# Group norm, attention, residual convolutions and a bidirectional selective scan

A Trainium2 kernel in Tile, and a series of changes to it. Each change is traced through the code, then its result is given.

The kernel takes a batch of images through group normalisation, attention, residual convolutions and a two-direction selective scan, with channels on the 128 partitions. TensorE forms the products in one-bank PSUM tiles under the tags `s`, `a`, `z`, `y` and in a few tiles of other PSUM pools. ScalarE applies the activations and copies many sums out, and VectorE and GpSimd do the elementwise work and, on VectorE, the recurrence. Each stage is a Python generator, and one image's scan ticks are interleaved with another image's stages at the `yield` statements. The framework orders accesses by tracked dependencies and by the slots of each tag, and a second program with `safe` set exists for attention denominators outside a range.

## The inputs

The reference program's inputs, by name, type and shape:

~~~text
x: float32 [4, 128, 64, 64]
L0_conv_Wq: float32 [128, 128]
L0_conv_bq: float32 [128]
L0_conv_Wk: float32 [128, 128]
L0_conv_bk: float32 [128]
L0_conv_Wv: float32 [128, 128]
L0_conv_bv: float32 [128]
L1_conv_weightsxx: float32 [64, 64, 5]
L1_conv_weightsidentity: float32 [64, 64, 6]
L1_conv_XhatXhat: float32 [128, 128, 5, 5]
L1_conv_identity: float32 [128, 128, 1, 1]
L1_conv_indsxx: int32 [5, 5]
L1_conv_indsidentity: int32 [5, 5]
L2_conv_Wx: float32 [128, 128]
L2_conv_bx: float32 [128]
L2_conv_Wp: float32 [128, 128]
L2_conv_bp: float32 [128]
L2_conv_f_conv_w: float32 [64, 4]
L2_conv_f_conv_b: float32 [64]
L2_conv_f_Wd: float32 [64, 64]
L2_conv_f_bd: float32 [64]
L2_conv_f_WB: float32 [64, 64]
L2_conv_f_WC: float32 [64, 64]
L2_conv_f_Alog: float32 [64, 64]
L2_conv_f_D: float32 [64]
L2_conv_r_conv_w: float32 [64, 4]
L2_conv_r_conv_b: float32 [64]
L2_conv_r_Wd: float32 [64, 64]
L2_conv_r_bd: float32 [64]
L2_conv_r_WB: float32 [64, 64]
L2_conv_r_WC: float32 [64, 64]
L2_conv_r_Alog: float32 [64, 64]
L2_conv_r_D: float32 [64]
L3_conv_offset_w1: float32 [128, 128, 3, 3]
L3_conv_offset_b1: float32 [128]
L3_conv_offset_w2: float32 [18, 128, 1, 1]
L3_conv_offset_b2: float32 [18]
L3_conv_main_w: float32 [128, 128, 3, 3]
L3_conv_main_b: float32 [128]
~~~

## The kernel

This version passes the check below. Parts that the changes do not touch are left out, as marked.

~~~python
from contextlib import ExitStack
from itertools import chain
import concourse.bass as bass
import concourse.tile as tile
from concourse import mybir
from concourse._compat import with_exitstack
from concourse.masks import make_identity
F32 = mybir.dt.float32
I32 = mybir.dt.int32
AF = mybir.ActivationFunctionType
ALU = mybir.AluOpType
AX = mybir.AxisListType
PSUM = bass.MemoryType.PSUM
DRAM = bass.MemoryType.DRAM
P = 128
GROUPS = 32
GN_EPS = 1e-5
CH = 1024
MM = 512
HALF = P // 2
PAD = 2
Z_LOW, Z_HIGH = 1e-25, 1e25
PRODUCT, HOP, SLOT, PACE, ENDPACE, AHEAD = 0.86, 1.7, 0.7, 2.8, 1.5, 4
BQ, BK, BX, BP, CONVB, BD, DSKIP, MAINB, CONVW, ALOG = 0, 1, 2, 3, 4, 5, 6, 7, 8, 12
@with_exitstack
def conv_preact_kernel(
# ... lines 27 to 30 left out
    ssm: bass.AP,
    vecs: bass.AP,
    bv: bass.AP,
    wxx: bass.AP,
# ... lines 35 to 41 left out
):
    nc = tc.nc
    B, C, H, W = x.shape
    L = H * W
    NCH = L // CH
    NST = vecs.shape[1] - ALOG
    KC = 4
    SG, NI = 32, P // 32
    NTAP = xhat.shape[1]
    HP, WP = H + 2 * PAD, W + 2 * PAD
    NJT = L // P
    NM = L // MM
    TPM = MM // P
    RPM = MM // W
    scale = float(C) ** -0.5
    xf = x.rearrange("b c h w -> b c (h w)")
    of = out.rearrange("b c h w -> b c (h w)")
    const = ctx.enter_context(tc.tile_pool(name="const", bufs=1))
    small = ctx.enter_context(tc.tile_pool(name="small", bufs=2))
    dram = ctx.enter_context(tc.tile_pool(name="dram", bufs=2, space=DRAM))
    ps = ctx.enter_context(tc.tile_pool(name="ps", bufs=1, space=PSUM))
    pools, ready = {}, set()
    more = None
    def bank(tag, name):
        return pools.get(tag, ps).tile([P, MM], F32, tag=tag, name=name)
    vec = const.tile([P, ALOG + NST], F32, name="vec")
    nc.scalar.dma_start(vec, vecs)
    wv = const.tile([P, C], F32, name="wv")
    nc.scalar.dma_start(wv, mats[:, 2, :])
    lower = ExitStack()
    pools["big"] = lower.enter_context(tc.tile_pool(name="big", bufs=1))
    pools["bg"] = lower.enter_context(tc.tile_pool(name="bg", bufs=2))
    setup = ExitStack()
    early = setup.enter_context(tc.tile_pool(name="early", bufs=1))
    wm = early.tile([P, 4, C], F32, name="wm")
    nc.scalar.dma_start(wm, mats[:, :4, :])
    wback = const.tile([P, 2, C], F32, name="wback")
    nc.scalar.dma_start(wback[:, 0, :], mats[:, 4, :])
    nc.scalar.dma_start(wback[:HALF, 1, :], mats[HALF:, 4, :])
    nc.scalar.dma_start(wback[HALF:, 1, :], mats[:HALF, 4, :])
    ident = const.tile([P, P], F32, name="ident")
    make_identity(nc, ident)
    ones = const.tile([P, P], F32, name="ones")
    nc.gpsimd.memset(ones, 1.0)
    mhalf = const.tile([P, 1], F32, name="mhalf")
    nc.gpsimd.memset(mhalf, -0.5)
    gcols = const.tile([P, 2, 32], F32, name="gcols")
    nc.gpsimd.memset(gcols, 0.0)
    gsz = C // GROUPS
    def col(i):
        return vec[:, i : i + 1]
    ssm_sb = early.tile([P, 3, HALF], F32, name="ssm_sb")
    nc.scalar.dma_start(ssm_sb, ssm)
    bdiag = const.tile([P, 3, C], F32, name="bdiag")
    nc.gpsimd.memset(bdiag, 0.0)
    for d in range(2):
        r = slice(d * HALF, (d + 1) * HALF)
        nc.gpsimd.tensor_copy(bdiag[r, :, r], ssm_sb[r, :, :])
    NK, NQ = P // SG, NST // NI
    a_neg = const.tile([P, NK * NQ], F32, name="a_neg")
    every = early.tile([P, NK, NQ, NI], F32, name="every")
    for k in range(NK):
        rates = vecs[k * SG : (k + 1) * SG, ALOG : ALOG + NST].unsqueeze(1)
        nc.scalar.dma_start(
            every[:, k].rearrange("p q j -> p (q j)"),
            rates.to_broadcast([SG, NI, NST]),
        )
    sel = const.tile([P, SG], F32, name="sel")
    skip = const.tile([P, P], F32, name="skip")
    wqk = const.tile([P, C], F32, name="wqk")
    bqk = const.tile([P, 1], F32, name="bqk")
    bv_c = const.tile([P, 1], F32, name="bv_c")
    nc.scalar.dma_start(bv_c, bv.rearrange("o c -> c o"))
    with tc.tile_pool(name="qk", bufs=1) as tmp:
        wt = tmp.tile([P, 2, C], F32, name="wt")
        for m in range(2):
            pw = bank("sa"[m], f"pw{m}")[:, :C]
            nc.tensor.transpose(pw, wm[:, m, :], ident)
            nc.vector.tensor_copy(wt[:, m, :], pw)
        pw = bank("z", "pwqk")
        nc.tensor.matmul(pw[:, :C], wt[:, 0, :], wt[:, 1, :], start=True, stop=True)
        nc.vector.tensor_scalar(wqk, pw[:, :C], scale, None, ALU.mult)
        pw = bank("s", "pbqk")
        nc.tensor.matmul(pw[:, 0:1], wt[:, 1, :], col(BQ), start=True, stop=True)
        nc.vector.tensor_scalar(bqk, pw[:, 0:1], scale, None, ALU.mult)
    zall = const.tile([P, B * NJT], F32, name="zall")
    zsel = const.tile([P, 1], F32, name="zsel")
    nc.vector.tensor_reduce(zsel, ident[:, 0:P:32], AX.X, ALU.add)
    wtap = const.tile([P, KC, C], F32, name="wtap")
    edge = const.tile([P, KC - 1], F32, name="edge")
    cbias = small.tile([P, 1], F32, tag="cbias", bufs=1, name="cbias")
    hbias = const.tile([P, 1], F32, name="hbias")
    def scan_constants():
        for k in range(KC):
            ptap = bank("z", f"ptap{k}")[:, :C]
            nc.tensor.matmul(
                ptap, col(CONVW + k).to_broadcast([P, P]), ident, start=True, stop=True
            )
            yield HOP
            nc.vector.tensor_tensor(wtap[:, k, :], wm[:, 3, :], ptap, ALU.mult)
        for t in range(KC - 1):
            nc.vector.tensor_reduce(
                edge[:, t : t + 1], vec[:, CONVW : CONVW + KC - 1 - t], AX.X, ALU.add
            )
        nc.vector.tensor_tensor(cbias, edge[:, 0:1], col(CONVW + KC - 1), ALU.add)
        nc.vector.scalar_tensor_tensor(cbias, cbias, col(BX), col(CONVB), ALU.mult, ALU.add)
        nc.vector.tensor_scalar(edge, edge, col(BX), -1.0, ALU.mult, ALU.mult)
        nc.vector.tensor_scalar(hbias, cbias, 0.5, None, ALU.mult)
        yield HOP
        mine = early.tile([P, NI], F32, name="mine")
        nc.vector.tensor_reduce(
            mine, ident.rearrange("p (s i) -> p i s", i=NI), AX.X, ALU.add
        )
        rates = every.rearrange("p k q i -> p (k q) i")
        mine = mine.unsqueeze(1).to_broadcast([P, NK * NQ, NI])
        nc.vector.tensor_tensor(rates, rates, mine, ALU.mult)
        nc.vector.tensor_reduce(a_neg, rates, AX.X, ALU.add)
        yield HOP
        nc.scalar.activation(a_neg, a_neg, AF.Exp)
        nc.vector.tensor_reduce(
            sel, ident.rearrange("p (s i) -> p s i", i=NI), AX.X, ALU.add
        )
        nc.vector.tensor_scalar(skip, ident, col(DSKIP), None, ALU.mult)
        yield HOP
        nc.vector.tensor_scalar(a_neg, a_neg, -1.0, None, ALU.mult)
        yield HOP
    SUM12, SUM34, HSUM, HDIF = 5, 6, 7, 8
    LSUM, LDIF = 9, 12
    cs = const.tile([P, 15, C], F32, name="cs")
    m3 = cs[:, : main_w.shape[1], :]
    kept = dram.tile([P, NTAP, C], F32, tag="kept", bufs=1, name="kept")
    kept_sums = dram.tile([P, 10, C], F32, tag="kept_s", bufs=1, name="kept_sums")
    def build_conv_weights(tmp, cw):
        taps5 = cw
        xx_sb = tmp.tile([P, NTAP, C], F32, name="xx_sb")
        nc.sync.dma_start(xx_sb, xhat)
        id_sb = tmp.tile([P, C], F32, name="id_sb")
        nc.sync.dma_start(id_sb, identity)
        picked = tmp.tile([P, 2, NTAP, C // 2], F32, name="picked")
        for n, (which, table, inds) in enumerate((("xx", wxx, indsxx), ("id", wid, indsid))):
            nr, oc = table.shape[1], table.shape[2]
            acc = picked[:, n]
            one = cw.rearrange("p k c -> p (k c)")[:, : NTAP * oc]
            one = one.rearrange("p (k o) -> p k o", o=oc)
            tab = tmp.tile([P, nr, oc], F32, name=f"tab{which}")
            nc.sync.dma_start(tab, table)
            ii = tmp.tile([P, NTAP], I32, name=f"ii{which}")
            nc.sync.dma_start(ii, inds.to_broadcast([P, NTAP]))
            fi = tmp.tile([P, NTAP], F32, name=f"fi{which}")
            nc.vector.tensor_copy(fi, ii)
            ng = tmp.tile([P, NTAP], F32, name=f"ng{which}")
# ... lines 193 to 195 left out
            for r in range(nr):
                hit = tmp.tile([P, NTAP], F32, name=f"hit{which}{r}")
# ... lines 198 to 207 left out
            def every(ap):
                return ap.rearrange("p k (o t) -> p k o t", t=2)[:, :NTAP, :, t]
# ... lines 210 to 222 left out
    ASIZE, VSIZE = HP * (W + PAD) + PAD, (H + 2) * (W + 2) + PAD
    def large(n, name):
        return pools["big"].tile([P, ASIZE], F32, tag=f"A{n % 2}", name=name)
    shared = {}
    def exchange(b):
        if b not in shared:
            shared[b] = shared.get(b - 1)
            if shared[b] is None:
                shared[b] = pools["big"].tile([P, L], F32, tag="xt", name="exchange")
        return shared[b]
    NRING = 8
    gn_work = const.tile([P, 2, 2 * 32], F32, name="gn_work")
    gn_sums = const.tile([P, 2, 32 // gsz], F32, name="gn_sums")
    def stats_tile(name):
        return small.tile([P, NM, 6], F32, tag=f"gn_st{name[0]}", name=f"st_{name}")
    class Sums:
        def __init__(self, name):
            self.sums = small.tile([P, 2, NM], F32, tag=f"gn_su{name[0]}", name=f"su_{name}")
            self.away = small.tile([P, 1], F32, tag=f"gn_aw{name[0]}", name=f"aw_{name}")
            self.begun = False
        def sum(self, i):
            return self.sums[:, 0, i : i + 1]
        def squares(self, i, x, pixel):
            if not self.begun:
                nc.scalar.activation(self.away, pixel, AF.Identity, scale=-1.0)
                self.begun = True
            out = junk if len(x.shape) == 2 else junk.rearrange("p (h w) -> p h w", w=W)
            nc.scalar.activation(
                out, x, AF.Square, bias=self.away, accum_out=self.sums[:, 1, i : i + 1]
            )
        def aggregate(self):
            total = gn_sums[:, 0, 0:2]
            nc.vector.tensor_reduce(total, self.sums, AX.X, ALU.add)
            nc.vector.tensor_scalar(gcols[:, :, 0], total, 1.0 / L, None, ALU.mult)
            nc.vector.tensor_tensor(self.away, gcols[:, 0, 0:1], self.away, ALU.add)
            nc.vector.scalar_tensor_tensor(
                gcols[:, 1, 0:1], self.away, self.away, gcols[:, 1, 0:1], ALU.mult, ALU.subtract
            )
    junk = const.tile([P, MM], mybir.dt.bfloat16, name="junk")
    def group_norm(st, name):
        def tile(tag, *shape):
            return small.tile([P, *shape], F32, tag=f"gn_{tag}", name=f"{tag}_{name}")
# ... lines 265 to 295 left out
    def normalise(dst, src, gn):
        nc.scalar.activation(dst, src, AF.Identity, scale=gn[0], bias=gn[1])
    def attention_start(b, xn):
# ... lines 299 to 305 left out
        v = pools["big"].tile([P, VSIZE], F32, tag="V", name=f"v_{b}")
        v = v[:, : NJT * C].rearrange("p (j c) -> p j c", c=C)
        pvs = {}
        def piece(i):
            cut = bass.ts(i, L // 4)
            normalise(xn[:, cut], xn[:, cut], gn)
        def keys(i):
            tag = "saz"[i % 3] if b == 0 else "s" if i < 3 else ("s", "s2")[i % 2]
            pvs[i] = bank(tag, f"pv_{b}_{i}").rearrange("p (t c) -> p t c", c=C)
            for t in range(TPM):
                nc.tensor.matmul(
                    pvs[i][:, t, :], xn[:, bass.ts(i * TPM + t, P)], wv, start=True, stop=True
                )
        def take(i):
            nc.scalar.copy(v[:, i * TPM : (i + 1) * TPM, :], pvs.pop(i))
        piece(0)
# ... lines 322 to 335 left out
    def attention(b, xs, xn, v, st, safe, loads):
# ... lines 337 to 339 left out
        N = NM * NJT
        def after(u, n, f, *args):
            later.setdefault(u + n, []).append((f, args))
        def queries(blk):
            pr = bank("s", f"pr_{b}_{blk}")
            nc.tensor.matmul(pr, wqk, xn[:, bass.ts(blk, MM)], start=True, stop=True)
            rq[blk] = pools["bg"].tile([P, MM], F32, tag="r", name=f"r_{b}_{blk}")
            nc.scalar.activation(rq[blk], pr, AF.Identity, bias=bqk)
        def row_max(blk):
            part = small.tile([P, TPM, NM], F32, tag="part", name=f"part_{b}_{blk}")
# ... lines 350 to 357 left out
            m = small.tile([P, TPM], F32, tag="rmax", name=f"rmax_{b}_{blk}")
# ... lines 359 to 361 left out
            mb[blk] = pools["bg"].tile([P, MM], F32, tag="w", bufs=4, name=f"mb_{b}_{blk}")
            nc.scalar.copy(mb[blk], pb)
        def spread(dst, cols):
            for t in range(TPM):
                nc.tensor.matmul(
                    dst[:, bass.ts(t, P)], cols[:, t : t + 1].to_broadcast([P, P]), ident,
                    start=True, stop=True,
                )
# ... lines 370 to 379 left out
        def values(u):
            blk, j = divmod(u, NJT)
            if j == 0:
                acc[blk] = bank("a", f"acc_{b}_{blk}")
            nc.tensor.matmul(
                acc[blk], v[:, j, :], ring[:, u % NRING, :], start=j == 0, stop=j == NJT - 1
            )
        due = []
        def sums_due(u):
            beside = "collected" in ready
            ready.discard("collected")
            if due and due[0][1] <= u and (beside or u >= due[0][2]):
                sums(due.pop(0)[0])
                return PRODUCT
            return 0.0
# ... lines 395 to 407 left out
        def side_sums(u):
            blk, j = divmod(u, NJT)
            eng, e = (nc.vector, nc.gpsimd)[j % 2], "dp"[j % 2]
            if j < 2:
                sides[blk, e] = fill.tile([P, MM], F32, tag=f"side{e}", name=f"side{e}_{blk}")
# ... lines 413 to 416 left out
        def evict_sums(blk):
            zs = None
            if not fill:
                zs = pools["bg"].tile([P, MM], F32, tag="zs", bufs=1, name=f"zs_{b}_{blk}")
                nc.scalar.copy(zs, zp.pop(blk))
            state[blk] = None, zs
        def evict(blk):
            raw = pools["bg"].tile([P, MM], F32, tag="raw", bufs=1, name=f"raw_{b}_{blk}")
            nc.scalar.copy(raw, acc.pop(blk))
            state[blk] = raw, state[blk][1]
# ... lines 427 to 439 left out
        def invert(blk):
            raw, pz = state[blk]
            z = zall[:, b * NJT + blk * TPM : b * NJT + (blk + 1) * TPM]
            nc.vector.tensor_copy(z, pz[:, :TPM])
            zr = small.tile([P, TPM], F32, tag="zr", name=f"zr_{b}_{blk}")
            nc.vector.reciprocal(zr, z)
            state[blk] = raw, zr
        def widen_out(blk):
            raw, zr = state[blk]
            pb = bank("z", f"pzb_{b}_{blk}")
            spread(pb, zr)
            state[blk] = raw, pb
# ... lines 452 to 462 left out
        HELD = 4
# ... lines 464 to 499 left out
        def taps_to(n):
            k = MM // C
            to = ring[:, n, :].rearrange("p (k c) -> p k c", c=C)
            part = kept[:, n * k : min((n + 1) * k, NTAP), :]
            if not fill and part.shape[1]:
                nc.sync.dma_start(to[:, : part.shape[1], :], part)
# ... lines 506 to 533 left out
    def conv(b, xs, tag, st, weights, k, finish, name, residual=False):
# ... lines 535 to 537 left out
        xp = pools["big"].tile([P, size], F32, tag=tag, name=f"xp{name}_{b}")
# ... lines 539 to 545 left out
        def piece(i):
            h0, h1 = i * H // 4, (i + 1) * H // 4
            normalise(xp[:, pad + h0 : pad + h1, pad : pad + W], xh[:, h0:h1, :], gn)
# ... lines 549 to 574 left out
    def last_weights():
        half, above = cs[:, LSUM : LSUM + 3, :], cs[:, LDIF : LDIF + 3, :]
        nc.vector.tensor_tensor(half, m3[:, 0:3, :], m3[:, 6:9, :], ALU.add)
        nc.vector.tensor_scalar(half, half, 0.5, None, ALU.mult)
        nc.vector.scalar_tensor_tensor(above, m3[:, 3:6, :], -0.5, half, ALU.mult, ALU.add)
        nc.vector.scalar_tensor_tensor(half, m3[:, 3:6, :], 0.5, half, ALU.mult, ALU.add)
    def conv_last(b, xs, st, finish):
        CK = CH // W // 2
        xp = pools["big"].tile([P, VSIZE], F32, tag="V", name=f"xpl_{b}")
# ... lines 584 to 587 left out
        xh = xs.rearrange("p (h w) -> p h w", w=W)
        def flat(t):
            return t.rearrange("p (h w) -> p h w", w=W)
        def piece(c):
            h0, h1 = 2 * CK * c + (c > 0), min(2 * CK * (c + 1) + 1, H)
            normalise(rows[:, 1 + h0 : 1 + h1, :], xh[:, h0:h1, :], gn)
        combined = {}
        def combine(c):
# ... lines 596 to 600 left out
            ):
                two = pools["hc"].tile([P, CH], F32, tag="hc", name=f"cb_{b}_{c}_{len(made)}")
# ... lines 603 to 606 left out
        def banks_of(c):
            if c % 2:
                return [bank(tag, f"pl{tag}_{b}_{c}") for tag in "sazy"]
            two = [
                pools["wide"].tile([P, CH], F32, tag="da", bufs=2, name=f"pl{n}_{b}_{c}")
                for n in range(2)
            ]
            return [t[:, bass.ts(h, MM)] for t in two for h in range(2)]
        def products(acc, view, w):
            for n, dx in enumerate((1, 0, 2)):
                to = slice(max(1 - dx, 0), W - max(dx - 1, 0))
# ... lines 618 to 621 left out
                )
        def part(c, y):
            return xs[:, bass.ts(c, CH)].rearrange("p (h t w) -> p h t w", t=2, w=W)[:, :, y, :]
        piece(0)
# ... lines 626 to 628 left out
        for c in range(NCH):
# ... lines 630 to 638 left out
            ts_ = pools["bg"].tile([P, MM], F32, tag="w", bufs=4, name=f"t_{b}_{c}")
# ... lines 640 to 661 left out
    def conv_pairs(b, xs, tag, st, st2, lean):
        NP, CK = H // 2, CH // W // 2
        WQ = W + PAD
# ... lines 665 to 671 left out
        diffs = pools["big"].tile([P, VSIZE], F32, tag="V", name=f"df_{b}")
        nc.gpsimd.memset(diffs[:, 2 * (NP + 1) * WQ :], 0.0)
        def by_rows(t, n):
            return [t[:, o : o + n * WQ].rearrange("p (h w) -> p h w", w=WQ) for o in (0, PAD)]
        def piece(i):
            h0, h1 = i * H // 4, (i + 1) * H // 4
            normalise(rows[:, PAD + h0 : PAD + h1, PAD:], xh[:, h0:h1, :], gn)
        def odd(j, n):
            nc.gpsimd.tensor_tensor(
                diffs[:, j * WQ : (j + n) * WQ].rearrange("p (h w) -> p h w", w=WQ),
                rows[:, 2 * j + 1 : 2 * (j + n) : 2, :], rows[:, 2 * j + 2 : 2 * (j + n) + 1 : 2, :],
                ALU.subtract,
            )
        def even(j, n):
            at = (NP + j) * WQ
            nc.gpsimd.tensor_tensor(
                diffs[:, at : at + n * WQ].rearrange("p (h w) -> p h w", w=WQ),
                rows[:, 2 * j + 1 : 2 * (j + n) : 2, :], rows[:, 2 * j : 2 * (j + n) - 1 : 2, :],
                ALU.subtract,
            )
        wide = pools.get("fill") if not lean else None
        if wide:
            NC = NP * WQ + PAD
            combos = wide.tile([P, 3, NC], F32, tag="combos", bufs=1, name="combos")
            nc.gpsimd.memset(combos[:, :, NP * WQ :], 0.0)
            views = [by_rows(combos[:, n, :], NP) for n in range(3)]
        def combine(j, n):
            for m, (p, q, op) in enumerate(
                ((1, 2, ALU.add), (0, 2, ALU.subtract), (3, 1, ALU.subtract))
            ):
                a, b_ = (rows[:, 2 * j + r : 2 * (j + n) + r - 1 : 2, :] for r in (p, q))
                nc.vector.tensor_tensor(views[m][0][:, j : j + n, :], a, b_, op)
        def differences(i):
            last = i == 3
            if wide:
                combine(8 * i, 8)
            odd(8 * i, 8 + last)
            even(8 * i + 1, 8 + last)
        padded, differ = by_rows(xp, HP), by_rows(diffs, 2 * (NP + 1))
        def image(r, dx):
            late = dx // PAD > 0
            dx -= late * PAD
            return padded[late][:, r : r + 2 * CK - 1 : 2, dx : dx + W]
        def diff(r, dx):
            late = dx // PAD > 0
            dx -= late * PAD
            return differ[late][:, r : r + CK, dx : dx + W]
        def combo(n):
            def view(r, dx):
                late = dx // PAD > 0
                dx -= late * PAD
                return views[n][late][:, r : r + CK, dx : dx + W]
            return view
        def chunk(t, c, y):
            v = t[:, bass.ts(c, CH)].rearrange("p (h t w) -> p h t w", t=2, w=W)
            return v[:, :, y, :]
        def flat(t):
            return t.rearrange("p (h w) -> p h w", w=W)
        piece(0)
        yield HOP / 2
        piece(1)
        differences(0)
        K5 = 5
        steps, done = [], None
        taps5 = more[0] if wide else exchange(b)[:, : NTAP * C].rearrange("p (k c) -> p k c", c=C)
        def matrix(w, dx):
            if w < SUM12:
                return taps5[:, w * K5 + dx, :]
            if w < HSUM:
                return cs[:, (w - SUM12) * K5 + dx, :]
            return more[1][:, w - HSUM, dx, :]
        def add(c, y, acc):
            i = 2 * c + y
            nc.vector.scalar_tensor_tensor(
                chunk(xs, c, y), flat(acc), 1.0, chunk(xs, c, y), ALU.mult, ALU.add,
                accum_out=st2.sum(i),
            )
            st2.squares(i, chunk(xs, c, y), xs[:, 0:1])
        for c in range(L // CH):
            j = c * CK
            if c < 2:
                piece(2 + c)
            if c < 3:
                differences(c + 1)
            accs = [
                (bank("s", f"pq_{b}_{c}"), ((SUM12, image, 2 * j + 2), (SUM34, image, 2 * j + 4))),
                (bank("a", f"pe0_{b}_{c}"),
                 ((0, image, 2 * j), (1, diff, j), (3, diff, j + 1))),
                (bank("z", f"pe1_{b}_{c}"),
                 ((0, image, 2 * j + 1), (2, diff, NP + j + 1), (4, diff, NP + j + 2))),
            ]
            if wide:
                total, first, last = (combo(n) for n in range(3))
                accs = [
                    (accs[0][0], (accs[0][1][1], (HSUM, total, j))),
                    (bank("y", f"pm_{b}_{c}"), ((HDIF, diff, j),)),
                    (accs[1][0], ((0, first, j), (3, diff, j + 1))),
                    (accs[2][0], ((2, last, j), (4, diff, NP + j + 2))),
                ]
            for n, (acc, parts) in enumerate(accs):
                k, total = 0, len(parts) * K5
                for w, view, r in parts:
                    for dx in range(K5):
                        k += 1
                        nc.tensor.matmul(
                            flat(acc), matrix(w, dx), view(r, dx),
                            start=k == 1, stop=k == total and (n == 0 or not lean),
                        )
                        if k == 3 and done is not None:
                            done()
                            done = None
                        if k % 3 == 0:
                            yield 3 * PRODUCT
                if n == 0:
                    qs = pools["bg"].tile([P, MM], F32, tag="w", bufs=4, name=f"q_{b}_{c}")
                    def done(acc=acc, qs=qs, c=c):
                        nc.scalar.copy(qs, acc)
                        for y in range(0 if lean else 2):
                            nc.gpsimd.tensor_tensor(
                                chunk(xs, c, y), chunk(xs, c, y), flat(qs), ALU.add
                            )
                    yield PRODUCT
                elif wide and n == 1:
                    def done(acc=acc, c=c):
                        for y, op in enumerate((ALU.subtract, ALU.add)):
                            nc.vector.tensor_tensor(
                                chunk(xs, c, y), chunk(xs, c, y), flat(acc), op
                            )
                else:
                    if lean:
                        nc.tensor.matmul(acc, ident, qs, start=False, stop=True)
                        yield PRODUCT
                    def done(acc=acc, c=c, y=n - len(accs) + 2):
                        add(c, y, acc)
        yield HOP
        done()
        ready.add((b, "convolved"))
        ready.discard("convolving")
        while b > 0 and "wide" in pools:
            yield HOP
    def scan_prep(b, xs, st, mats4):
        bc, dd, dxd, xcd, xsd = mats4
        pad = KC - 1
        xn = pools["big"].tile([P, VSIZE], F32, tag="V", name=f"xn2_{b}")
        nc.gpsimd.memset(xn[:, :pad], 0.0)
        nc.gpsimd.memset(xn[:, pad + L : 2 * pad + L], 0.0)
        gn = yield from group_norm(st, f"s{b}")
        def piece(*chunks):
            for i in chunks:
                cut = slice(i * MM, (i + 1) * MM)
                normalise(xn[:, pad + cut.start : pad + cut.stop], xs[:, cut], gn)
            for i in {i // 2 for i in chunks if i % 2}:
                nc.sync.dma_start(xsd[:, bass.ts(i, CH)], xs[:, bass.ts(i, CH)])
        piece(0)
        piece(NM - 1)
        yield HOP
        return scan_operands(b, xn, mats4, piece)
    def scan_operands(b, xn, mats4, piece):
        bc, dd, dxd, xcd, xsd = mats4
        pad = KC - 1
        EVERY = 5
        xc = large(b, f"xc_{b}")[:, :L]
        delta = exchange(b)
        pts, ths, pzs, pbs, us = {}, {}, {}, {}, {}
# ... lines 836 to 855 left out
        def halves(i):
# ... lines 857 to 861 left out
            ths[i] = pt if b > 0 else pools["bg"].tile(
# ... lines 863 to 873 left out
        def product(i, m, tag):
            pb = bank(tag, f"pb{m}_{b}_{i}")
            nc.tensor.matmul(pb, bdiag[:, m, :], xc[:, bass.ts(i, MM)], start=True, stop=True)
            return pb
        def row(i, m):
            bs = pools["bg"].tile([P, MM], F32, tag="w", bufs=4, name=f"bs{m}_{b}_{i}")
            (nc.scalar.copy if m == 1 or b > 0 else nc.vector.tensor_copy)(bs, pbs.pop((i, m)))
            c, h = divmod(i, CH // MM)
            nc.sync.dma_start(bc[m - 1][c][:, bass.ts(h, MM)], bs)
        def softplus(i):
            pz = pzs[i]
            nc.scalar.activation(delta[:, bass.ts(i, MM)], pz, AF.Relu, bias=col(BD))
            nc.scalar.activation(pz, pz, AF.Abs, bias=col(BD))
        def digits(i):
            cut = bass.ts(i, MM)
            pz, u = pzs.pop(i), us[i]
            nc.vector.scalar_tensor_tensor(pz, u, 1.0, pz, ALU.subtract, ALU.subtract)
            nc.vector.tensor_tensor(delta[:, cut], delta[:, cut], pz, ALU.subtract)
        def join(c):
            for i in range(c * CH // MM, (c + 1) * CH // MM):
                cut = bass.ts(i, MM)
                eng = nc.vector if b > 0 and c >= NCH // 2 else nc.gpsimd
                eng.tensor_tensor(delta[:, cut], delta[:, cut], us.pop(i), ALU.add)
            nc.sync.dma_start(dd[c], delta[:, bass.ts(c, CH)])
        def drives(c):
            cut = bass.ts(c, CH)
            nc.gpsimd.tensor_tensor(xc[:, cut], delta[:, cut], xc[:, cut], ALU.mult)
            nc.sync.dma_start(dxd[c], xc[:, cut])
        def delta_product(i):
            pzs[i] = product(i, 0, ring["pz", i])
        def row_product(i, m):
            pbs[i, m] = product(i, m, "a")
        def exp(i):
            nc.scalar.activation(pzs[i], pzs[i], AF.Exp, scale=-1.0)
            tag = ("r", "r", "raw", "zs")[i % 4]
            us[i] = pools["bg"].tile(
                [P, MM], F32, tag=tag, bufs=2 if tag == "r" else 1, name=f"u1_{b}_{i}"
            )
            nc.scalar.activation(us[i], pzs[i], AF.Identity, bias=ones[:, 0:1])
        def logs(i, j):
            for n in range(i, j):
                nc.scalar.activation(us[n], us[n], AF.Ln)
# ... lines 916 to 919 left out
        def at(slot, f, *args):
            slots.setdefault(slot, []).append((f, args))
# ... lines 922 to 935 left out
        PER = CH // MM
# ... lines 937 to 958 left out
    KG = NK // 2
    TICKS = NCH * 2 * NQ * KG
    def scan_core(mats4, ynds, before, widen, result):
# ... lines 962 to 968 left out
        def to_pool(i):
            if i not in pooled:
                n = i % 5
                pooled[i] = (
                    i % 3 == 2 if "wide" in pools
                    else n == 1 if "drives" in ready
                    else n % 2 == 0 if "operands" in ready else n % 2 == 1
                )
            return pooled[i]
        def at(i):
            b, c, d, q, g = ticks[i]
            n = (d * KG + g) * NQ + q
            return slice(n, n + 1)
        def load(i):
            b, c, d, q, g = ticks[i]
            (bmat, cmat), dd, dxd, xcd, _ = mats4[b]
            if q == 0:
                assert (b, "operands", c) in ready
                for name, src in (("de", dd), ("dx", dxd)):
                    t = pools["rep"].tile([P, CH], F32, tag=name, name=f"{name}_{b}_{c}_{d}_{g}")
                    k = d * KG + g
                    src = src[c, k * SG : (k + 1) * SG].unsqueeze(1)
                    nc.sync.dma_start(t, src.to_broadcast([SG, NI, CH]))
                    rep[name, b, c, d, g] = t
            if g == 0:
                for name, src in (("b", bmat), ("c", cmat)):
                    t = pools["rows"].tile([P, CH], F32, tag=name, name=f"{name}r_{b}_{c}_{d}_{q}")
                    n = d * NST + q * NI
                    nc.sync.dma_start(t, src[c, n : n + NI].unsqueeze(0).to_broadcast([SG, NI, CH]))
                    rows[name, b, c, d, q] = t
            if d == 0 and q == NQ - 2 and g == 0:
                xcs[b, c] = pools["rows"].tile([P, CH], F32, tag="xc", bufs=1, name=f"xcr_{b}_{c}")
                nc.sync.dma_start(xcs[b, c], xcd[c])
        def decay(i, h):
            b, c, d, q, g = ticks[i]
            if h == 0:
                das[i] = []
            elif "wide" in pools:
                return
            size = CH if "wide" in pools else MM
            pool = pools.get("wide") or pools["s2"]
            da = pool.tile([P, size], F32, tag="da", bufs=2 if size == CH else 3, name=f"da_{i}_{h}")
            das[i].append(da)
            nc.scalar.activation(
                da, rep["de", b, c, d, g][:, bass.ts(h, size)], AF.Exp, scale=a_neg[:, at(i)]
            )
        def drive(i):
            b, c, d, q, g = ticks[i]
            dbs[i] = pools["rows"].tile([P, CH], F32, tag="db", name=f"db_{i}")
            nc.gpsimd.tensor_tensor(dbs[i], rep["dx", b, c, d, g], rows["b", b, c, d, q], ALU.mult)
        def recur(i):
            b, c, d, q, g = ticks[i]
            hc = pools["hc"].tile([P, CH], F32, tag="hc", name=f"hc_{i}")
            db, before = dbs.pop(i), 0.0 if c == 0 else last[b][:, at(i)]
            size = CH // len(das[i])
            for n, da in enumerate(das.pop(i)):
                cut = bass.ts(n, size)
                h = hc[:, cut] if to_pool(i) else da
                nc.vector.tensor_tensor_scan(h, da, db[:, cut], before, ALU.mult, ALU.add)
                before = h[:, size - 1 : size]
                if not to_pool(i):
                    nc.vector.tensor_tensor(
                        hc[:, cut], h, rows["c", b, c, d, q][:, cut], ALU.mult
                    )
            hcs[i], hold[i] = hc, before
        def keep(i):
            b, c, d, q, g = ticks[i]
            if i not in hold:
                return
            end = hold.pop(i)
            if b not in last:
                last[b] = small.tile([P, NK * NQ], F32, tag="last", name=f"last_{b}")
            if c + 1 < NCH:
                nc.scalar.copy(last[b][:, at(i)], end)
        def weigh(i):
            b, c, d, q, g = ticks[i]
            if to_pool(i):
                nc.gpsimd.tensor_tensor(hcs[i], hcs[i], rows["c", b, c, d, q], ALU.mult)
        def collect(i):
            b, c, d, q, g = ticks[i]
            if g + 1 < KG:
                return
            single = (b, c, d) == (B - 1, NCH - 1, 1) and q >= NQ - 2
            if q % 2 == 0 and not single:
                return
            if q < 2:
                yacc[0] = bank("y", f"y_{b}_{c}_{d}")
            y = yacc[0]
            for back in range(0 if single else 1, -1, -1):
                first = i - back * KG - KG + 1
                for h in range(CH // MM):
                    for gg in range(KG):
                        r = h * HALF + gg * SG
                        nc.tensor.matmul(
                            y[r : r + SG, :], sel, hcs[first + gg][:, bass.ts(h, MM)],
                            start=q == back, stop=False, tile_position=(0, r), skip_group_check=True,
                        )
                for gg in range(KG):
                    del hcs[first + gg]
            ready.add("collected")
            if q + 1 < NQ:
                return
            for h in range(CH // MM):
                r = slice(h * HALF, (h + 1) * HALF)
                nc.tensor.matmul(
                    y[r, :], skip[:, d * HALF : (d + 1) * HALF], xcs[b, c][:, bass.ts(h, MM)],
                    start=False, stop=True, tile_position=(0, h * HALF), skip_group_check=True,
                )
            pieces = [c * (CH // MM) + h for h in range(CH // MM)]
            if d == 1:
                pieces = [NM - 1 - m for m in pieces]
            rs = [slice(h * HALF, (h + 1) * HALF) for h in range(CH // MM)]
            if (b, c, d) == (B - 1, NCH - 1, 1):
                yt = result()
                for m, r in zip(pieces, rs):
                    nc.scalar.copy(yt[r, bass.ts(m, MM)][:, ::-1], y[r, :])
                return
            ys = pools["bg"].tile([P, MM], F32, tag="ys", name=f"ys_{b}_{c}_{d}")
            nc.scalar.copy(ys if d == 0 else ys[:, ::-1], y)
            for m, r in zip(pieces, rs):
                nc.sync.dma_start(ynds[b][m][r, :], ys[r, :])
        n = len(ticks)
        def do(step, i, *args):
            if 0 <= i < n:
                step(i, *args)
        for i in range(-AHEAD, n + 4):
            if (i + AHEAD) % TICKS == 0 and i + AHEAD < n:
                before((i + AHEAD) // TICKS)
            do(drive, i + 2)
            do(keep, i - 1)
            late = i + 1 < n and i >= 0 and widen()
            if not late:
                do(decay, i + 1, 0)
            do(recur, i)
            if late:
                do(keep, i)
                late()
                do(decay, i + 1, 0)
            do(weigh, i - 1)
            do(collect, i - 3)
            yield i
            do(decay, i + 1, 1)
            do(load, i + AHEAD)
            yield i
    def scan_end(b, xs, st, yt, pieces):
        for i in pieces:
            cut = bass.ts(i, MM)
            po = bank("saz"[i % 3], f"po_{b}_{i}")
            nc.tensor.matmul(po, ident, xs[:, cut], start=True, stop=False)
            nc.tensor.matmul(po, wback[:, i % 2, :], yt[:, cut], start=False, stop=True)
            yield 2 * PRODUCT
            nc.scalar.activation(
                xs[:, cut], po, AF.Identity, bias=col(BP), accum_out=st.sum(i)
            )
            yield PRODUCT
            st.squares(i, xs[:, cut], xs[:, i * MM : i * MM + 1])
    def program(safe):
        nonlocal more
        mats4, ynds, ends = {}, {}, {}
        ready.clear()
        shared.clear()
        if safe:
            nc.sync.dma_start(cs[:, :10, :], kept_sums)
        def load(tile, b):
            for c in range(NCH):
                nc.sync.dma_start(tile[:, bass.ts(c, CH)], xf[b][:, bass.ts(c, CH)])
                yield 0.0
        def start(b, after=0):
            while b > 0 and (b - 1, "read") not in ready:
                yield 0.0
            for _ in range(after):
# ... lines 1140 to 1145 left out
        def front(b, xn, v):
# ... lines 1147 to 1153 left out
            def mat(name):
                return dram.tile([NCH, P, CH], F32, tag=name, name=f"{name}_{b}")
            mats4[b] = (
                [mat("bm"), mat("cm")], mat("dd"), mat("dxd"), mat("xcd"),
                dram.tile([P, L], F32, tag="xsd", bufs=B, name=f"xsd_{b}"),
            )
            ynds[b] = dram.tile([NM, P, MM], F32, tag="ynd", bufs=B, name=f"ynd_{b}")
# ... lines 1161 to 1165 left out
        def stage(b, pieces, done):
            if b not in ends:
                xs = pools["big"].tile([P, L], F32, tag=("xt", "A0")[b % 2], name=f"xt_{b}")
# ... lines 1169 to 1179 left out
        def end(b, pieces):
            xs, st, yt = ends[b]
            yield from scan_end(b, xs, st, yt, pieces)
        def back(b):
            xs, st, _ = ends[b]
            def put(i, acc):
                cut = bass.ts(i, MM)
                to = pools["bg"].tile([P, MM], F32, tag="w", bufs=4, name=f"o_{b}_{i}")
                nc.scalar.activation(to, acc, AF.Identity, bias=col(MAINB))
                nc.sync.dma_start(of[b][:, cut], to)
# ... lines 1190 to 1206 left out
        PER = CH // MM
# ... lines 1208 to 1221 left out
        with ExitStack() as es, tc.manual_schedule():
            if safe:
                pools["big"] = es.enter_context(tc.tile_pool(name="big_safe", bufs=1))
                pools["bg"] = es.enter_context(tc.tile_pool(name="bg_safe", bufs=2))
            banks = es.enter_context(ExitStack())
            pools["s2"] = banks.enter_context(tc.tile_pool(name=f"narrow{safe}", bufs=1, space=PSUM))
            pools.pop("wide", None)
            turns = []
            def widen():
                wide = (B - 1, "all") in ready or "convolving" in ready
                def swap():
# ... lines 1233 to 1236 left out
                    pools[new] = banks.enter_context(
                        tc.tile_pool(name=f"{new}{safe}_{len(turns)}", bufs=1, space=PSUM)
# ... lines 1239 to 1241 left out
            if not safe:
                with tc.tile_pool(name="fill", bufs=2) as pools["fill"]:
                    while not (0, "begun") in ready:
                        next(work)
                    more = [
                        pools["fill"].tile([P, NTAP, C], F32, tag="taps", bufs=1, name="taps"),
                        pools["fill"].tile([P, 2, 5, C], F32, tag="more", bufs=1, name="more"),
                    ]
                    with tc.tile_pool(name="tables", bufs=1) as tmp:
# ... lines 1251 to 1257 left out
            pools["rep"] = es.enter_context(tc.tile_pool(name=f"rep{safe}", bufs=3))
            pools["rows"] = es.enter_context(tc.tile_pool(name=f"rows{safe}", bufs=3))
            pools["hc"] = es.enter_context(tc.tile_pool(name=f"hc{safe}", bufs=8))
            pace = PACE
            def before(b):
                nonlocal pace
                while (b, "operands", 0) not in ready:
                    next(work)
                if b + 1 == B:
                    pace = ENDPACE
            def result():
                while (B - 1, "staged") not in ready:
                    next(work, None)
                return ends[B - 1][2]
# ... lines 1272 to 1288 left out
    fit = small.tile([P, B * NJT], F32, tag="fit", bufs=1, name="fit")
# ... lines 1290 to 1292 left out
    fits = small.tile([P, 1], F32, tag="fits", bufs=1, name="fits")
    nc.vector.tensor_reduce(fits, fit, AX.X, ALU.add)
    out_of_range = small.tile([P, 1], I32, tag="oor", bufs=1, name="out_of_range")
# ... lines 1296 to 1304 left out
    def both(name):
        return np.concatenate([np.asarray(i[f"{l2}f_{name}"]), np.asarray(i[f"{l2}r_{name}"])])
    def c_of(a):
        return np.asarray(a).reshape(P, -1)
# ... lines 1309 to 1311 left out
    def radial(a):
        return np.repeat(np.asarray(a).transpose(1, 2, 0), 2, axis=0)
    def taps(a):
        a = np.asarray(a)
        return a.transpose(1, 2, 3, 0).reshape(a.shape[1], -1, a.shape[0])
# ... lines 1317 to 1331 left out
def kernel(**inputs):
# ... lines 1333 to 1337 left out
    args = [
        nc.dram_tensor(k, v.shape, mybir.dt.from_np(v.dtype), kind="ExternalInput").ap()
# ... lines 1340 to 1342 left out
    args.append(nc.dram_tensor("out_0_dram", shape, F32, kind="ExternalOutput").ap())
# ... lines 1344 to 1348 left out
~~~

## The check

Each version is built for the chip and then run in the instruction-level simulator with its race detector on. The run must end, and the outputs must be finite and agree with the reference within bounds. A version can fail by a data race (a PSUM bank conflict among them), a semaphore race, a deadlock, NaN or inf, wrong values, a read of memory that it has not written, or a refusal by the build. The simulator fills memory that was never written with NaN and refuses most reads of bytes that still belong to an earlier tile. Tile gives a tile its slot at its first write; tiles of one tag take their slots in the order in which the code first writes them, while other ready work may be reordered; a deadlock over slots is found when the kernel is built.

## Change 1, to the kernel above

~~~diff
--- before.py
+++ after.py
@@ -107,7 +107,13 @@
             rates.to_broadcast([SG, NI, NST]),
         )
     sel = const.tile([P, SG], F32, name="sel")
-    skip = const.tile([P, P], F32, name="skip")
+    skip = const.tile([P, 2], F32, name="skip")
+    for d in range(2):
+        for h in range(2):
+            nc.scalar.dma_start(
+                skip[h * HALF : (h + 1) * HALF, d : d + 1],
+                vecs[d * HALF : (d + 1) * HALF, DSKIP : DSKIP + 1],
+            )
     wqk = const.tile([P, C], F32, name="wqk")
     bqk = const.tile([P, 1], F32, name="bqk")
     bv_c = const.tile([P, 1], F32, name="bv_c")
@@ -161,7 +167,6 @@
         nc.vector.tensor_reduce(
             sel, ident.rearrange("p (s i) -> p s i", i=NI), AX.X, ALU.add
         )
-        nc.vector.tensor_scalar(skip, ident, col(DSKIP), None, ALU.mult)
         yield HOP
         nc.vector.tensor_scalar(a_neg, a_neg, -1.0, None, ALU.mult)
         yield HOP
@@ -996,9 +1001,14 @@
                     n = d * NST + q * NI
                     nc.sync.dma_start(t, src[c, n : n + NI].unsqueeze(0).to_broadcast([SG, NI, CH]))
                     rows[name, b, c, d, q] = t
-            if d == 0 and q == NQ - 2 and g == 0:
-                xcs[b, c] = pools["rows"].tile([P, CH], F32, tag="xc", bufs=1, name=f"xcr_{b}_{c}")
-                nc.sync.dma_start(xcs[b, c], xcd[c])
+            if q == 0 and g == 0:
+                t = pools["rows"].tile([P, MM], F32, tag="xc", bufs=2, name=f"xcr_{b}_{c}_{d}")
+                for h in range(CH // MM):
+                    nc.sync.dma_start(
+                        t[h * HALF : (h + 1) * HALF, :],
+                        xcd[c, d * HALF : (d + 1) * HALF, bass.ts(h, MM)],
+                    )
+                xcs[b, c, d] = t
         def decay(i, h):
             b, c, d, q, g = ticks[i]
             if h == 0:
@@ -1051,8 +1061,6 @@
             single = (b, c, d) == (B - 1, NCH - 1, 1) and q >= NQ - 2
             if q % 2 == 0 and not single:
                 return
-            if q < 2:
-                yacc[0] = bank("y", f"y_{b}_{c}_{d}")
             y = yacc[0]
             for back in range(0 if single else 1, -1, -1):
                 first = i - back * KG - KG + 1
@@ -1061,19 +1069,25 @@
                         r = h * HALF + gg * SG
                         nc.tensor.matmul(
                             y[r : r + SG, :], sel, hcs[first + gg][:, bass.ts(h, MM)],
-                            start=q == back, stop=False, tile_position=(0, r), skip_group_check=True,
+                            start=False, stop=q == NQ - 1, tile_position=(0, r), skip_group_check=True,
                         )
                 for gg in range(KG):
                     del hcs[first + gg]
             ready.add("collected")
-            if q + 1 < NQ:
+            if (b, c, d) == (B - 1, NCH - 1, 1):
+                take(i)
+        def preset(i):
+            b, c, d, q, g = ticks[i]
+            if q == 0 and g == 0:
+                yacc[0] = bank("y", f"y_{b}_{c}_{d}")
+                nc.scalar.activation(
+                    yacc[0], xcs.pop((b, c, d)), AF.Identity, scale=skip[:, d : d + 1]
+                )
+        def take(i):
+            b, c, d, q, g = ticks[i]
+            if (q, g) != (NQ - 1, KG - 1):
                 return
-            for h in range(CH // MM):
-                r = slice(h * HALF, (h + 1) * HALF)
-                nc.tensor.matmul(
-                    y[r, :], skip[:, d * HALF : (d + 1) * HALF], xcs[b, c][:, bass.ts(h, MM)],
-                    start=False, stop=True, tile_position=(0, h * HALF), skip_group_check=True,
-                )
+            y = yacc[0]
             pieces = [c * (CH // MM) + h for h in range(CH // MM)]
             if d == 1:
                 pieces = [NM - 1 - m for m in pieces]
@@ -1105,6 +1119,9 @@
                 late()
                 do(decay, i + 1, 0)
             do(weigh, i - 1)
+            if i < n + 3:
+                do(take, i - 4)
+            do(preset, i - 4)
             do(collect, i - 3)
             yield i
             do(decay, i + 1, 1)
~~~

The change replaces the closing `skip` matmuls with `preset`, a ScalarE write of the skip term into `y`, onto which all `sel` matmuls accumulate with `start=False`. Two things are to be checked: whether the written-bits of bank `y` are set wherever the first `sel` matmuls land, and whether each `y` is preset before its first sum and read by `take` before `yacc[0]` is replaced.

Tag `y` has one slot in `ps`, so every `y` tile is the same bank. The wide path of `conv_pairs` writes it as `pm`: five `HDIF` matmuls, the first with `start`, each over `CH / 2` = 512 columns and 128 partitions, which sets every written-bit. The Trainium skill's PSUM page states that ScalarE writes leave these bits alone and that a matmul without the start flag adds where the bit is set. `preset` writes all 512 columns on 128 partitions and no `sel` matmul clears a bit, so the first sums add to the skip term.

Let t be a group's first tick; `KG` is 2. `load` fills `xcs[b, c, d]` in trip t - 4. The previous group's last tick is t - 1: its `collect` runs in trip t + 2 and its `take` in t + 3. `preset` binds the new tile in t + 4. The first `collect` that sums has q = 1, g = 1, tick t + 3, hence trip t + 6. For the final group `collect` calls `take` itself in trip n + 2, and `if i < n + 3` drops the second call. Every `y` is preset, summed and read in that order.

Verdict: it passes the check.

Result: the version passed the check.

## Change 2, to the kernel above

~~~diff
--- before.py
+++ after.py
@@ -20,7 +20,7 @@
 HALF = P // 2
 PAD = 2
 Z_LOW, Z_HIGH = 1e-25, 1e25
-PRODUCT, HOP, SLOT, PACE, ENDPACE, AHEAD = 0.86, 1.7, 0.7, 2.8, 1.5, 4
+PRODUCT, HOP, SLOT, PACE, ENDPACE, AHEAD = 0.86, 1.7, 0.7, 2.77, 1.5, 4
 BQ, BK, BX, BP, CONVB, BD, DSKIP, MAINB, CONVW, ALOG = 0, 1, 2, 3, 4, 5, 6, 7, 8, 12
 @with_exitstack
 def conv_preact_kernel(
@@ -747,46 +747,80 @@
                 accum_out=st2.sum(i),
             )
             st2.squares(i, chunk(xs, c, y), xs[:, 0:1])
-        for c in range(L // CH):
-            j = c * CK
+        def advance(c):
             if c < 2:
                 piece(2 + c)
             if c < 3:
                 differences(c + 1)
+        def group(acc, parts, begun=False):
+            nonlocal done
+            k, of_all = 0, len(parts) * K5
+            for w, view, r in parts:
+                for dx in range(K5):
+                    k += 1
+                    nc.tensor.matmul(
+                        flat(acc), matrix(w, dx), view(r, dx),
+                        start=k == 1 and not begun, stop=k == of_all, skip_group_check=lean,
+                    )
+                    if k == 3 and done is not None:
+                        done()
+                        done = None
+                    if k % 3 == 0:
+                        yield 3 * PRODUCT
+        NCK, held, owns = L // CH, {}, {}
+        def shared_of(c):
+            j = c * CK
+            held[c] = bank("sz"[c % 2], f"pq_{b}_{c}")
+            yield from group(
+                held[c], ((SUM12, image, 2 * j + 2), (SUM34, image, 2 * j + 4))
+            )
+        def second_of(c):
+            nonlocal done
+            j, acc = c * CK, held.pop(c)
+            yield from group(
+                acc, ((0, image, 2 * j + 1), (2, diff, NP + j + 1), (4, diff, NP + j + 2)), True
+            )
+            done = lambda: add(c, 1, acc)
+        def first_of(c):
+            nonlocal done
+            j, acc = c * CK, owns.pop(c)
+            yield from group(
+                acc, ((0, image, 2 * j), (1, diff, j), (3, diff, j + 1)), True
+            )
+            done = lambda: add(c, 0, acc)
+        def part(c):
+            owns[c] = bank("a", f"pe0_{b}_{c}")
+            nc.scalar.copy(owns[c], held[c])
+        for c in range(NCK + 1 if lean else 0):
+            if c < NCK:
+                advance(c)
+                yield from shared_of(c)
+                done = lambda c=c: part(c)
+            if c > 0:
+                yield from second_of(c - 1)
+            else:
+                yield HOP
+                done()
+                done = None
+            if c < NCK:
+                yield from first_of(c)
+        for c in range(0 if lean else NCK):
+            j = c * CK
+            advance(c)
+            total, first, last = (combo(n) for n in range(3))
             accs = [
-                (bank("s", f"pq_{b}_{c}"), ((SUM12, image, 2 * j + 2), (SUM34, image, 2 * j + 4))),
-                (bank("a", f"pe0_{b}_{c}"),
-                 ((0, image, 2 * j), (1, diff, j), (3, diff, j + 1))),
-                (bank("z", f"pe1_{b}_{c}"),
-                 ((0, image, 2 * j + 1), (2, diff, NP + j + 1), (4, diff, NP + j + 2))),
+                (bank("s", f"pq_{b}_{c}"), ((SUM34, image, 2 * j + 4), (HSUM, total, j))),
+                (bank("y", f"pm_{b}_{c}"), ((HDIF, diff, j),)),
+                (bank("a", f"pe0_{b}_{c}"), ((0, first, j), (3, diff, j + 1))),
+                (bank("z", f"pe1_{b}_{c}"), ((2, last, j), (4, diff, NP + j + 2))),
             ]
-            if wide:
-                total, first, last = (combo(n) for n in range(3))
-                accs = [
-                    (accs[0][0], (accs[0][1][1], (HSUM, total, j))),
-                    (bank("y", f"pm_{b}_{c}"), ((HDIF, diff, j),)),
-                    (accs[1][0], ((0, first, j), (3, diff, j + 1))),
-                    (accs[2][0], ((2, last, j), (4, diff, NP + j + 2))),
-                ]
             for n, (acc, parts) in enumerate(accs):
-                k, total = 0, len(parts) * K5
-                for w, view, r in parts:
-                    for dx in range(K5):
-                        k += 1
-                        nc.tensor.matmul(
-                            flat(acc), matrix(w, dx), view(r, dx),
-                            start=k == 1, stop=k == total and (n == 0 or not lean),
-                        )
-                        if k == 3 and done is not None:
-                            done()
-                            done = None
-                        if k % 3 == 0:
-                            yield 3 * PRODUCT
+                yield from group(acc, parts)
                 if n == 0:
                     qs = pools["bg"].tile([P, MM], F32, tag="w", bufs=4, name=f"q_{b}_{c}")
                     def done(acc=acc, qs=qs, c=c):
                         nc.scalar.copy(qs, acc)
-                        for y in range(0 if lean else 2):
+                        for y in range(2):
                             nc.gpsimd.tensor_tensor(
                                 chunk(xs, c, y), chunk(xs, c, y), flat(qs), ALU.add
                             )
~~~

The change lets the lean `conv_pairs` accumulate odd rows onto the shared sum in `held` and even rows onto its ScalarE copy in `owns`, and sets `PACE` to 2.77. Two things are to be checked: whether bank `a` has its written-bits set when `first_of` adds with `start=False`, and whether `part(c)` reads `held[c]` after `shared_of(c)` and before `second_of(c)`.

Bank `a` is one slot of `ps`. Before the lean convolution, `values` of the same image writes it: `acc[blk]` spans 512 columns and 128 partitions, with `start=j == 0`. The Trainium skill's PSUM page states that such a matmul sets the bits of its columns and that ScalarE writes neither set nor clear them. `first_of` passes `begun` as `True`, so the lean loop never clears bank `a`. Its 15 matmuls add to what `nc.scalar.copy(owns[c], held[c])` wrote.

`shared_of(c)` issues 10 matmuls and closes them with `stop`. `part(c)` is then stored in `done` and runs after the third matmul of `second_of(c - 1)`, or after one `yield` for c = 0. `second_of(c)` comes one trip later, so the copy sees the shared sum alone.

Slots also come free in time. `add(c - 1, 0)`, the last reader of `owns[c - 1]`, runs inside `shared_of(c)`, before `part(c)`. `add(c - 2, 1)`, the last reader of `held[c - 2]`, runs inside `first_of(c - 1)`, before `shared_of(c)` takes the same one of `"sz"`. These orders lie within one generator and hold at either `PACE`.

Verdict: it passes the check.

Result: the version passed the check.

## Change 3, on top of change 2

This one passes the check and is taken as given; a later change starts from it.

~~~diff
--- before.py
+++ after.py
@@ -732,7 +732,7 @@
         piece(1)
         differences(0)
         K5 = 5
-        steps, done = [], None
+        done = None
         taps5 = more[0] if wide else exchange(b)[:, : NTAP * C].rearrange("p (k c) -> p k c", c=C)
         def matrix(w, dx):
             if w < SUM12:
@@ -825,16 +825,13 @@
                                 chunk(xs, c, y), chunk(xs, c, y), flat(qs), ALU.add
                             )
                     yield PRODUCT
-                elif wide and n == 1:
+                elif n == 1:
                     def done(acc=acc, c=c):
                         for y, op in enumerate((ALU.subtract, ALU.add)):
                             nc.vector.tensor_tensor(
                                 chunk(xs, c, y), chunk(xs, c, y), flat(acc), op
                             )
                 else:
-                    if lean:
-                        nc.tensor.matmul(acc, ident, qs, start=False, stop=True)
-                        yield PRODUCT
                     def done(acc=acc, c=c, y=n - len(accs) + 2):
                         add(c, y, acc)
         yield HOP
~~~

## Change 4, to the kernel above

~~~diff
--- before.py
+++ after.py
@@ -1061,7 +1061,7 @@
                         r = h * HALF + gg * SG
                         nc.tensor.matmul(
                             y[r : r + SG, :], sel, hcs[first + gg][:, bass.ts(h, MM)],
-                            start=q == back, stop=False, tile_position=(0, r), skip_group_check=True,
+                            start=False, stop=q == NQ - 1, tile_position=(0, r), skip_group_check=True,
                         )
                 for gg in range(KG):
                     del hcs[first + gg]
~~~

The change issues every `sel` matmul in `collect` with `start=False` and sets `stop` on those of the last `q`. Two things are to be checked: whether the first sums of each `y` tile replace what bank `y` held rather than add to it, and whether the `skip` matmuls still accumulate onto `y` after a `stop` has been given.

All `y` tiles and the wide path's `pm` tiles share tag `y`, which has one slot in `ps`, so they are one bank. Each `pm` sum is five matmuls over 512 columns and 128 partitions, which leaves every written-bit set. `start=q == back` was true at q = 1, back = 1, once for each of the four 32-partition strips, and cleared the bits there. Now no `sel` matmul starts a group. The Trainium skill's PSUM page states that a matmul without the start flag adds where the bit is set.

The first `collect` that sums, at b = 0, c = 0, d = 0, therefore takes the slot with a matmul that must read the bank's old contents. They are the last chunk's `pm` sum, bytes of an earlier tile, and the simulator refuses the read. A chip would be harmed too: the old sum would enter `y`, and each later group would add to the one before.

The `skip` matmuls have `start=False` and `skip_group_check=True`. A `stop` clears no bit, so they would still accumulate after it. That place holds, but the first `sel` matmul of the group is reached earlier.

Verdict: it reads memory that it has not written, or goes out of bounds.

Result: the version read memory that it had not written, or went out of bounds.

~~~text
RuntimeError: Attempt to read data for psum tensor y_0_0_0_2649 (id: 375) accessed memory that's potentially conflicting with
  - pm_0_3_2069 (line 66, id: 320)
~~~

## Change 5, on top of change 3

~~~diff
--- before.py
+++ after.py
@@ -20,7 +20,7 @@
 HALF = P // 2
 PAD = 2
 Z_LOW, Z_HIGH = 1e-25, 1e25
-PRODUCT, HOP, SLOT, PACE, ENDPACE, AHEAD = 0.86, 1.7, 0.7, 2.77, 1.5, 4
+PRODUCT, HOP, SLOT, PACE, ENDPACE, AHEAD = 0.86, 1.7, 0.7, 2.8, 1.5, 4
 BQ, BK, BX, BP, CONVB, BD, DSKIP, MAINB, CONVW, ALOG = 0, 1, 2, 3, 4, 5, 6, 7, 8, 12
 @with_exitstack
 def conv_preact_kernel(
@@ -770,7 +770,7 @@
         NCK, held, owns = L // CH, {}, {}
         def shared_of(c):
             j = c * CK
-            held[c] = bank("sz"[c % 2], f"pq_{b}_{c}")
+            held[c] = bank("saz"[2 * c % 3], f"pq_{b}_{c}")
             yield from group(
                 held[c], ((SUM12, image, 2 * j + 2), (SUM34, image, 2 * j + 4))
             )
~~~

The change takes the bank of `held[c]` from `"saz"[2 * c % 3]` instead of `"sz"[c % 2]` and sets `PACE` to 2.8. Two things are to be checked: whether the slot of each `held[c]` is free at its first write in `shared_of`, and whether `part(c)` can write `owns[c]` in bank `a` while `held[c]` is still to be read.

For c = 0, 1, 2, 3 the index `2 * c % 3` is 0, 2, 1, 0, so `held[c]` takes `s`, `z`, `a`, `s`. Each tag has one slot in `ps`. When `shared_of(2)` begins, slot `a` belongs to `owns[1]`. Its last reader is `add(1, 0)`, a VectorE instruction that needs the sums of `first_of(1)` and nothing from `shared_of(2)`. The slot can come free, and `held[2]` takes it.

`part(2)` runs after the third matmul of `second_of(1)`. It calls `bank("a", ...)` for `owns[2]` and issues `nc.scalar.copy(owns[2], held[2])`. That copy is the first write of `owns[2]`, so it needs the only slot of `a`. The slot is held by `held[2]`. `held[2]` gives it up only after all its accesses, and the copy is one of them; `second_of(2)` and `add(2, 1)` follow. The copy waits for its own completion, at any `PACE`.

`decay` runs on ScalarE as well. With that engine held at the copy, `recur` gets no `da`, the three `db` slots and three `c` slots of `rows` stay held, and the build finds the deadlock.

Verdict: it deadlocks.

Result: the version deadlocked.

~~~text
DeadlockException: Deadlock detected!
Tile db_218_7556 (needed by I-7557, InstTensorTensor from kernel.py::1049) is waiting for a slot of tag 'db' of pool 'rowsFalse' (bufs=3); all of that tag's slots are held by db_215_7508, db_216_7525, db_217_7547.
Tile cr_0_3_0_14_7566 (needed by I-7567, InstDMACopy from kernel.py::1028) is waiting for a slot of tag 'c' of pool 'rowsFalse' (bufs=3); all of that tag's slots are held by cr_0_3_0_11_7478, cr_0_3_0_12_7506, cr_0_3_0_13_7542.
Tile pe0_1_2_7523 (needed by I-7524, InstTensorCopy from kernel.py::793) is waiting for a slot of tag 'a' of pool 'ps' (bufs=1); all of that tag's slots are held by pq_1_2_7489.
If the tiles on a line above must be live at the same time, raise bufs= for their tag or give some of them another tag.
  line 1375, in kernel: with tile.TileContext(nc) as tc:
~~~
